# Linear attention, top-2 expert FFN, minimal GRU, cosine-routed expert FFN

A Trainium2 kernel in raw Bass, and a series of changes to it. Each change is traced through the code, then its result is given.

The kernel handles 32 tiles of 128 tokens, eight sequences of four tiles, with one instruction stream per engine ordered by counting semaphores. Layer-normalised tiles are transposed and projected to query, key and value; feature pairs pass through four `ex` slots filled by Activation and emptied by Pool or Vector. Causal linear attention forms products within a tile by a triangular matmul and carries a running state across the tiles of a sequence in `bank[5]`. Tokens are then scattered by expert into blocks, gathered, passed through the expert matmuls and scattered back as results. A second layer runs a gated recurrence and a second set of experts, and the sums are stored from `x`.

## The inputs

The reference program's inputs, by name, type and shape:

~~~text
L0_attn_x: float32 [8, 512, 128]
L0_attn_Wqkv: float32 [384, 128]
L0_attn_bqkv: float32 [384]
L0_attn_Wout: float32 [128, 128]
L0_attn_bout: float32 [128]
L0_attn_gamma: float32 [128]
L0_attn_beta: float32 [128]
L0_ffn_gate_w: float32 [8, 128]
L0_ffn_gate_up_w: float32 [8, 1024, 128]
L0_ffn_down_w: float32 [8, 128, 512]
L1_attn_Wz: float32 [2, 128, 128]
L1_attn_bz: float32 [2, 128]
L1_attn_Wh: float32 [2, 128, 128]
L1_attn_bh: float32 [2, 128]
L1_ffn_Wp: float32 [128, 128]
L1_ffn_sim_matrix: float32 [8, 128]
L1_ffn_temperature: float32 []
L1_ffn_W1: float32 [8, 128, 512]
L1_ffn_b1: float32 [8, 512]
L1_ffn_W2: float32 [8, 512, 128]
L1_ffn_b2: float32 [8, 128]
~~~

## The kernel

This version passes the check below. Parts that the changes do not touch are left out, as marked.

~~~python
import concourse.bass as bass
from concourse import mybir
from concourse.alu_op_type import AluOpType as ALU
from contextlib import ExitStack
P = 128
B, S, D = 8, 512, 128
NT = B * S // P
TPS = S // P
H, HE = 16, 8
E, F = 8, 512
FC = F // P
NBLK = 2 * NT + E
ROW = D + 2
TAG, WGT = D, D + 1
FEAT_EPS = 1e-4
LN_EPS = 1e-5
NORM_EPS = 1e-12
LOADS = 4
TPL = NT // LOADS
NXG, NXT, NYB = 8, 3, 4
NEXP = 8
BIG = 3.0e38
EARLY, SHARE = 3, 4
FEAT_POOL = 12
O_FROM = 8
ROUTE_STEPS = 60
class Chain:
    def __init__(self, engine, sem):
        self.engine, self.sem, self.n = engine, sem, 0
    def add(self, ins):
        ins.then_inc(self.sem, 1)
        self.n += 1
    def wait(self):
        self.engine.wait_ge(self.sem, self.n)
    def link(self, ins):
        self.add(ins)
        self.wait()
def after(engine, sem, n):
    if n > 0:
        engine.wait_ge(sem, n)
def build(nc, x_d, wqkv_d, bqkv_d, wout_d, bout_d, gamma_d, beta_d, gatew_d, gu_d, dw_d,
          wz_d, bz_d, wh_d, bh_d, wp_d, sim_d, temp_d, w1_d, b1_d, w2_d, b2_d, list0_d, list1_d, res_d, out_d):
    fp32, bf16 = mybir.dt.float32, mybir.dt.bfloat16
    i32, u32 = mybir.dt.int32, mybir.dt.uint32
    ACT = mybir.ActivationFunctionType
    AX = mybir.AxisListType
    ctx = ExitStack()
    with ctx:
        def sb(name, shape, dt=fp32):
            return ctx.enter_context(nc.sbuf_tensor(name, shape, dt))
        def sem(name):
            return ctx.enter_context(nc.semaphore(name))
        def sems(name, n=2):
            return [sem(f"{name}{k}") for k in range(n)]
        x = sb("x", [P, NT * D])
        xn = sb("xn", [P, NT * ROW])
        xnT = sb("xnT", [P, NT * P])
        attn_o = xnT
        gu = sb("gu", [P, E * 2 * F])
        dw = sb("dw", [P, E * FC * D])
# ... lines 61 to 69 left out
        ident = sb("ident", [P, P])
        ones = sb("ones", [P, NT * E])
        tri = sb("tri", [P, P])
        smask = sb("smask", [P, P + H])
# ... lines 74 to 108 left out
        bex = [sb(f"bex{l}", [1, NBLK], i32) for l in range(2)]
        def part(a, at, size, n):
            return [a[:, at + k * size:at + (k + 1) * size] for k in range(n)]
        rt = part(tmp, 0, NT * E, 8)
        NEX = 4
        QKV_BANKS = (2, 6)
# ... lines 115 to 132 left out
        def col(a, k):
            return a.rearrange("p (t r) -> p t r", r=ROW)[:, :, k]
        NG = gu.shape[1] // ROW
        FILL = [(gu[:, 0:NG * ROW], 0, NG), (dw[:, 0:(NBLK - NG) * ROW], NG, NBLK - NG)]
        ps = ctx.enter_context(nc.psum_tensor("ps", [P, 8 * 512], fp32))
# ... lines 138 to 175 left out
        SMALL = [(wqkv, wqkv_d), (wout, wout_d), (gatew, gatew_d), (wz, wz_d), (wh, wh_d), (wps[:, 0:D], wp_d),
                 (boutr, bout_d), (bzh[:, 0:2], bz_d), (bzh[:, 2:4], bh_d), (sim, sim_d)]
        BCAST = [(bqkvb, bqkv_d), (gammab, gamma_d), (betab, beta_d), (tempb, temp_d), (b2b, b2_d)]
        NSMALL = 16 * (len(SMALL) + len(BCAST))
# ... lines 180 to 182 left out
        lists = [list0_d, list1_d]
        def group(a, k, n=TPL):
            return a[:, k * n * D:(k + 1) * n * D].rearrange("p (t d) -> p t d", d=D)
        def heads(a, n=HE):
            return a.rearrange("p (h c) -> p h c", c=n)
        def qkv(t, k):
            return big[:, (3 * t + k) * D:(3 * t + k + 1) * D]
        def by_pool(t):
            return t >= EARLY and t % SHARE != SHARE - 1
        def outers(t):
            return sum(by_pool(i) == by_pool(t) for i in range(t + 1))
        def outer(engine, t):
            after(engine, tri_psum, t - 2)
            return engine.tensor_tensor(out=kvx[t % 3].rearrange("p (h f e) -> p h f e", h=H, f=HE),
                                        in0=heads(qkv(t, 2)).unsqueeze(3).to_broadcast([P, H, HE, HE]),
                                        in1=heads(qkv(t, 1)).unsqueeze(2).to_broadcast([P, H, HE, HE]), op=ALU.mult)
# ... lines 199 to 204 left out
        def _(sp):
            for k in range(LOADS):
                sp.dma_start(group(x, k), x_rows[:, k * TPL:(k + 1) * TPL, :]).then_inc(x_in[k], 16)
            sp.wait_ge(small_in, NSMALL)
            sp.wait_ge(fill_ready, len(FILL))
# ... lines 210 to 231 left out
            def load_results(l):
                n = (l + 1) * NBLK
                for s in range(NYB):
                    sp.wait_ge(y_out[s], 16 * n // NYB)
                if l == 0:
                    sp.wait_ge(y_psum, n)
                else:
                    sp.wait_ge(x_added, LOADS)
                for k in range(LOADS):
                    for p in range(2):
                        sp.dma_start(group(y[p], k), res_rows[:, p * NT + k * TPL:p * NT + (k + 1) * TPL, :])\
                            .then_inc(y_in[l][k], 16)
# ... lines 244 to 249 left out
            for k in range(LOADS):
                sp.wait_ge(out_ready, k + 1)
                sp.dma_start(out_rows[:, k * TPL:(k + 1) * TPL, :], group(x, k)).then_inc(stored, 16)
            sp.wait_ge(stored, 16 * LOADS)
        @block.gpsimd
        def _(pool):
# ... lines 256 to 263 left out
            def select(t, pattern, base, mult, op, value):
                c.add(pool.affine_select(out=t, in_=t, compare_op=op, fill=value, base=base, pattern=pattern,
                                         channel_multiplier=mult))
# ... lines 267 to 281 left out
            def tag(l, k):
                if 2 * l + k:
                    pool.wait_ge(listed[2 * l + k - 1], 16 * NT)
                c.link(pool.iota(col(xn[:].bitcast(i32), TAG), [[P, NT]], base=k * NT * P, channel_multiplier=1))
                if k == 0:
                    pool.wait_ge(weights_ready, l + 1)
                c.link(pool.tensor_copy(col(xn[:], WGT), wgt[k][:]))
            def scatter(l, i):
                k, t = i // NT, i % NT
                if t == 0:
                    tag(l, k)
                if i == 0:
                    pool.wait_ge(dest_ready, l + 1)
                    pool.wait_ge(xn_dve, (l + 1) * NT // 2)
                    pool.wait_ge(xn_act, (l + 1) * NT // 2)
                    pool.wait_ge(list_filled[l], 16 * len(FILL))
                pool.indirect_dma_start(lists[l], bass.IndirectOffsetOnAxis(ap=dst[l][k][:, t:t + 1], axis=0),
                                        xn[:, t * ROW:(t + 1) * ROW], None).then_inc(listed[2 * l + k], 16)
            def put_result(n):
                pool.wait_ge(y_ready, n + 1)
                pool.indirect_dma_start(res_d, bass.IndirectOffsetOnAxis(ap=xg[n % NXG][:, TAG:TAG + 1].bitcast(u32), axis=0),
                                        yb[n % NYB], None).then_inc(y_out[n % NYB], 16)
            for u in range(FEAT_POOL):
                qk = big[:, 2 * u * 3 * D:(2 * u + 2) * 3 * D].rearrange("p (t c) -> p t c", t=2)[:, :, 0:2 * D]
                pool.wait_ge(feat_max, u + 1)
                c.link(pool.tensor_scalar(ex[u % NEX], ex[u % NEX], 1.0, None, ALU.min))
                pool.tensor_tensor(out=qk, in0=ex[u % NEX].rearrange("p (t c) -> p t c", t=2), in1=qk, op=ALU.add)\
                    .then_inc(feat_ready, 1)
            pool.wait_ge(feat_ready, FEAT_POOL)
            pool.wait_ge(feat_dve, NT // 2 - FEAT_POOL)
            pool.wait_ge(blocks_ready, 1)
            for t in range(NT):
# ... lines 314 to 330 left out
            def sum_results(l):
                for k in range(LOADS):
                    pool.wait_ge(y_in[l][k], 32)
                    pool.tensor_tensor(out=group(y[0], k), in0=group(y[0], k), in1=group(y[1], k), op=ALU.add)\
                        .then_inc(y_summed, 1)
# ... lines 336 to 342 left out
        def _(pe):
# ... lines 344 to 346 left out
            def cols(j, n=P):
                return slice(j * n, (j + 1) * n)
            def to_channels(l):
                for g in range(B + 1):
                    if g < B:
                        n = l * B + g
                        pe.wait_ge(xn_dve, (n + 1) * TPS // 2)
                        pe.wait_ge(xn_act, (n + 1) * TPS // 2)
                        after(pe, xT_ready, n - 1)
                        for j in range(TPS):
                            t = g * TPS + j
                            ins = xpose(bank[g % 2][:, cols(j)], xn[:, t * ROW:t * ROW + D], ident[:])
                        ins.then_inc(xT_psum, 1)
                    if g > 0:
                        yield g - 1
            def to_qkv(u):
                after(pe, qkv_biased, u - 1)
                for k in range(2):
                    t = 2 * u + k
                    ins = mm(bank[QKV_BANKS[u % 2] + k][:, 0:3 * D], xnT[:, cols(t)], wqkv[:], start=True, stop=True)
                ins.then_inc(qkv_psum, 1)
            for g in to_channels(0):
                pe.wait_ge(xT_ready, g + 1)
                for j in range(TPS):
                    t = g * TPS + j
                    ins = mm(bank[4][:, cols(t, E)], xnT[:, cols(t)], gatew[:], start=True, stop=True)
                ins.then_inc(scored, 1)
                to_qkv(g)
            def ranks(l):
                pe.wait_ge(picks_ready, l + 1)
                mm(bank[5][:, 0:256], upper16[:], m16[:], start=True, stop=True)
                mm(bank[5][:, 256:512], ones16[:], m16[:], start=True, stop=True).then_inc(ranks_psum, 1)
            for u in range(B, NT // 2):
                if u == B + 4:
                    ranks(0)
                to_qkv(u)
            pe.wait_ge(simn_ready, 1)
            xpose(bank[0][:, 0:E], sim[:], ident[0:E, 0:E])
            xpose(bank[0][:, P:2 * P], wps[:, 0:D], ident[:]).then_inc(simT_psum, 1)
            pe.wait_ge(simT_ready, 1)
            mm(bank[0][:, 0:E], wpT[:], simT[:], start=True, stop=True).then_inc(simT_psum, 1)
            pe.wait_ge(simT_ready, 2)
            def running(t):
                pair = 2 * (t % 2)
                if by_pool(t):
                    pe.wait_ge(kvx_pool, outers(t))
                else:
                    pe.wait_ge(kvx_ready, outers(t))
                after(pe, prod_ready, t - 1)
                mm(bank[pair], tri[:], kvx[t % 3][:, 0:512], start=True, stop=True)
                mm(bank[pair + 1], tri[:], kvx[t % 3][:, 512:1024], start=True, stop=True).then_inc(tri_psum, 1)
            def ksums(t):
                if t % TPS == 0:
                    after(pe, kq_ready, t // TPS)
                mm(bank[6][:, cols(t % TPS)], tri[:], qkv(t, 1), start=True, stop=True).then_inc(ksum_psum, 1)
            def update(t):
                g, j = t // TPS, t % TPS
                after(pe, state_ready, g * (TPS - 1) + j)
                mm(bank[5][:, 0:P], qkv(t, 1), qkv(t, 2), start=(j == 0), stop=True, skip_group_check=True)
                mm(bank[5][:, P:P + H], qkv(t, 1), ones[:, 0:H], start=False, stop=True,
                   skip_group_check=True).then_inc(state_psum, 1)
            def across(g):
                pe.wait_ge(state_ready, (g + 1) * (TPS - 1))
                pe.wait_ge(qT_ready, g + 1)
                after(pe, sums_ready, g)
                for j in range(1, TPS):
                    lhs = qT[g % 2][:, cols(j)]
                    mm(bank[7][:, cols(j)], lhs, stt[j - 1][:, 0:P], start=True, stop=True)
                    ins = mm(bank[7][:, cols(j, H)], lhs, stt[j - 1][:, P:P + H], start=True, stop=True)
                ins.then_inc(inter_psum, 1)
            def xpose_out(g):
                pe.wait_ge(att_ready, g + 1)
                pe.wait_ge(qT_ready, g + 1)
                for j in range(TPS):
                    ins = xpose(bank[4][:, cols(j)], att[:, cols(j)], ident[:])
                ins.then_inc(aT_psum, 1)
            def project(g):
                pe.wait_ge(aT_ready, g + 1)
                for j in range(TPS):
                    mm(bank[4][:, cols(j)], ones[0:1, 0:P], boutr[:], start=True, stop=False)
                    ins = mm(bank[4][:, cols(j)], aT[:, cols(j)], wout[:], start=False, stop=True)
                ins.then_inc(o_psum, 1)
            def xpose_q(g):
                if g:
                    pe.wait_ge(o_ready, g)
                else:
                    pe.wait_ge(picks_ready, 1)
                for j in range(TPS):
                    ins = xpose(bank[4][:, cols(j)], qkv(g * TPS + j, 0), ident[:])
                ins.then_inc(qT_psum, 1)
            for g in range(B):
                t = g * TPS
                running(t)
                if g:
                    across(g - 1)
                else:
                    pe.wait_ge(dest_ready, 1)
                update(t)
# ... lines 445 to 459 left out
            def ffn(l):
                wa, wb, wid = (gu, dw[:], 2 * F) if l == 0 else (w1, w2, F)
                first = l * NBLK
                def load_xpose(n):
                    pe.wait_ge(xg_in[n % NXG], 16 * (n // NXG + 1))
                    after(pe, xgT_ready, n)
                    xpose(bank[6][:, cols(n % NXT)], xg[n % NXG][:, 0:D], ident[:]).then_inc(xgT_psum, 1)
                def expert(n):
                    return pe.value_load(bex[l][0:1, n - first:n - first + 1], min_val=0, max_val=E - 1)
                def up(n, e):
                    pe.wait_ge(xgT_ready, n + 1)
                    after(pe, pre_ready if l else act_ready, n - first - 1)
                    mm(bank[n % 2], xgT[n % NXT], wa[:, bass.ds(e * wid, F)], start=True, stop=True).then_inc(gate_psum, 1)
                    if l == 0:
                        after(pe, h_ready, n - 1)
                        mm(bank[2 + n % 2], xgT[n % NXT], wa[:, bass.ds(e * wid + F, F)], start=True, stop=True)\
                            .then_inc(up_psum, 1)
                def down(n, e):
                    pe.wait_ge(hT_ready, n + 1)
                    after(pe, y_ready, n)
                    for fc in range(FC):
                        ins = mm(bank[7][:, cols(n % 2)], hT[n % 2][:, cols(fc)],
                                 wb[:, bass.ds(e * FC * D + fc * D, D)], start=(fc == 0), stop=(fc == FC - 1))
                    ins.then_inc(y_psum, 1)
                def xpose_h(n):
                    pe.wait_ge(h_ready, n + 1)
                    after(pe, hT_ready, n)
                    for fc in range(FC):
                        ins = xpose(bank[5][:, cols(fc)], fh[n % 2][:, cols(fc)], ident[:])
                    ins.then_inc(hT_psum, 1)
# ... lines 490 to 493 left out
                for b in range(NBLK + 2):
# ... lines 495 to 506 left out
                    if 1 <= b <= NBLK:
                        xpose_h(n - 1)
                    if l == 0 and b == 1:
                        project(B - 1)
                    if b + 1 < NBLK:
# ... lines 512 to 516 left out
            for g in to_channels(1):
                pe.wait_ge(xT_ready, B + g + 1)
                after(pe, proj_ready, g - 1)
                for j in range(TPS):
                    at = (2 + 2 * (g % 2)) * 512 + j * 256
                    ins = mm(ps[:, at:at + D + E], xnT[:, cols(g * TPS + j)], wps[:], start=True, stop=True)
                ins.then_inc(proj_psum, 1)
            def gru(l, g):
                n = 2 * g + l if g else l
                s = l
                after(pe, gru_scan, order.index((l, g - 1)) + 1 if g else 0)
                if l:
                    pe.wait_ge(gru_scan, order.index((0, g)) + 1)
                rhs = xnT[:, cols(g, S)] if l == 0 else gh1[g % 2]
                mm(bank[2 * s], wz[:, cols(l)], rhs, start=True, stop=True)
                mm(bank[2 * s + 1], wh[:, cols(l)], rhs, start=True, stop=True).then_inc(gru_psum, 1)
            def gru_out(g):
                pe.wait_ge(gru_scan, order.index((1, g)) + 1)
                after(pe, gruT_added, g)
                for j in range(TPS):
                    ins = xpose(bank[7][:, cols(j)], gh2[g % 2][:, cols(j)], ident[:])
                ins.then_inc(gruT_psum, 1)
            gru(0, 0)
            ranks(1)
            gru(0, 1)
            for g in range(B):
                gru(1, g)
                if g + 2 < B:
                    gru(0, g + 2)
                gru_out(g)
            pe.wait_ge(w2_in, 16 * 3 * E)
            pe.wait_ge(gruT_added, B)
            pe.wait_ge(dest_ready, 2)
            ffn(1)
        @block.scalar
        def _(act):
            fn = nc.scalar.activation
            for to, src in SMALL:
                act.dma_start(to[:], src).then_inc(small_in, 16)
            for to, src in BCAST:
                act.dma_start(to[:], src.partition_broadcast(P)).then_inc(small_in, 16)
            def normalise(l, t):
                fn(xn[:, t * ROW:t * ROW + D], x[:, t * D:(t + 1) * D], ACT.Identity, bias=ln[:, 2 * NT + t:2 * NT + t + 1],
                   scale=ln[:, NT + t:NT + t + 1]).then_inc(xn_act, 1)
            def exponentials(u):
                act.wait_ge(qkv_biased, u + 1)
                after(act, feat_ready, u - NEX + 1)
                qk = big[:, 2 * u * 3 * D:(2 * u + 2) * 3 * D].rearrange("p (t c) -> p t c", t=2)[:, :, 0:2 * D]
                fn(ex[u % NEX].rearrange("p (t c) -> p t c", t=2), qk, ACT.Exp).then_inc(feat_exp, 1)
            LAG = 4
            def tokens(l):
                def root(k):
                    act.wait_ge(var_ready, (LOADS + 1) * l + k + 1)
                    c8 = slice(3 * NT + k * TPL, 3 * NT + (k + 1) * TPL)
                    d8 = slice(4 * NT + k * TPL, 4 * NT + (k + 1) * TPL)
                    fn(ln[:, d8], ln[:, c8], ACT.Sqrt).then_inc(sqrt_ready, 1)
                def normalise_group(k):
                    act.wait_ge(rstd_ready, (LOADS + 1) * l + k + 1)
                    for t in range(k * TPL + 1, (k + 1) * TPL, 2):
                        normalise(l, t)
                def evict_group(k):
                    for g in range(k * TPL // TPS, (k + 1) * TPL // TPS):
                        act.wait_ge(xT_psum, l * B + g + 1)
                        fn(xnT[:, g * S:(g + 1) * S], bank[g % 2], ACT.Copy).then_inc(xT_ready, 1)
                        if l == 0 and g >= LAG:
                            exponentials(g - LAG)
                        if l == 1:
                            act.wait_ge(proj_psum, g + 1)
                            after(act, proj_read, g - 1)
                            at = (2 + 2 * (g % 2)) * 512
                            pj = ps[:, at:at + 1024].rearrange("p (j c) -> p j c", j=TPS)
                            fn(sq[g % 2].rearrange("p (j c) -> p j c", j=TPS), pj[:, :, 0:D], ACT.Square)
                            fn(lg[:, g * TPS * E:(g + 1) * TPS * E].rearrange("p (j e) -> p j e", j=TPS),
                               pj[:, :, D:D + E], ACT.Copy).then_inc(proj_ready, 1)
                root(0)
                root(1)
                if l:
                    for p in range(2):
                        act.wait_ge(listed[p], 16 * NT)
                for k in range(LOADS):
                    normalise_group(k)
                    if l == 0 and k == LOADS - 1:
                        act.wait_ge(sim_sq, 1)
                        fn(simn[:, 1:2], simn[:, 0:1], ACT.Sqrt).then_inc(sim_root, 1)
                    if k + 2 < LOADS:
                        root(k + 2)
                    if k:
                        evict_group(k - 1)
                evict_group(LOADS - 1)
            def gap_exps(l):
                act.wait_ge(gap_ready, l + 1)
                fn(rs[5][:], rs[4][:], ACT.Exp).then_inc(gap_exp, 1)
            act.wait_ge(var_ready, 1)
            tokens(0)
            for u in range(B - LAG, NT // 2):
                exponentials(u)
                if u == B + 1:
                    gap_exps(0)
            def evict_aT(g):
                act.wait_ge(aT_psum, g + 1)
                fn(aT, bank[4], ACT.Copy).then_inc(aT_ready, 1)
            def evict_o(g):
                act.wait_ge(o_psum, g + 1)
                fn(attn_o[:, g * S:(g + 1) * S], bank[4], ACT.Copy).then_inc(o_ready, 1)
            for g in range(B):
                if g:
                    evict_aT(g - 1)
                    evict_o(g - 1)
                act.wait_ge(qT_psum, g + 1)
                fn(qT[g % 2], bank[4], ACT.Copy).then_inc(qT_ready, 1)
            def ffn(l):
                first = l * NBLK
                def evict_x(n):
                    act.wait_ge(xgT_psum, n + 1)
                    after(act, gate_psum if l else up_psum, n - NXT + 1)
                    fn(xgT[n % NXT], bank[6][:, (n % NXT) * P:(n % NXT + 1) * P], ACT.Copy).then_inc(xgT_ready, 1)
                def evict_h(n):
                    act.wait_ge(hT_psum, n + 1)
                    after(act, y_psum, n - 1)
                    fn(hT[n % 2], bank[5], ACT.Copy).then_inc(hT_ready, 1)
                evict_x(first)
                evict_x(first + 1)
                for b in range(NBLK):
                    n = first + b
                    if l == 0:
                        act.wait_ge(gate_psum, n + 1)
                        after(act, h_ready, n - 1)
                        fn(fa[n % 2], bank[n % 2], ACT.Gelu).then_inc(act_ready, 1)
                        if b == 4:
                            act.wait_ge(var_ready, LOADS + 1)
                            fn(ln[:, 4 * NT:5 * NT], ln[:, 3 * NT:4 * NT], ACT.Sqrt).then_inc(sqrt_ready, 1)
                        if O_FROM <= b < O_FROM + NT:
                            t0 = b - O_FROM
                            if t0 == 0:
                                act.wait_ge(rstd_ready, LOADS + 1)
                            fn(attn_o[:, t0 * D:(t0 + 1) * D], attn_o[:, t0 * D:(t0 + 1) * D], ACT.Identity,
                               bias=ln[:, 2 * NT + t0:2 * NT + t0 + 1], scale=ln[:, NT + t0:NT + t0 + 1]).then_inc(o_normed, 1)
                    else:
                        act.wait_ge(pre_ready, b + 1)
                        after(act, hT_psum, n - 1)
                        fn(fh[n % 2], fa[n % 2], ACT.Gelu).then_inc(h_ready, 1)
                    if b + 2 < NBLK:
                        evict_x(n + 2)
                    if l == 0 and b < 2:
                        (evict_aT, evict_o)[b](B - 1)
                    if l and b:
# ... lines 663 to 666 left out
            tokens(1)
            act.wait_ge(norms_ready, 1)
            fn(rs[2][:], rs[0][:], ACT.Sqrt).then_inc(sqrt_ready, 1)
            gap_exps(1)
            for n, (l, g) in enumerate(order):
                act.wait_ge(gru_psum, n + 1)
                s = g % 2
                last = max([k for k in range(n) if order[k][1] % 2 == s], default=-1)
                after(act, gru_scan, last + 1)
                fn(ga[s], bank[2 * l], ACT.Sigmoid, bias=bzh2[:, l:l + 1], scale=-1.0)
                fn(gz[s], bank[2 * l], ACT.Sigmoid, bias=bzh[:, l:l + 1])
                fn(gs[s], bank[2 * l + 1], ACT.Sigmoid, bias=bzh[:, 2 + l:3 + l]).then_inc(gru_act, 1)
            ffn(1)
        @block.vector
        def _(dve):
            v = nc.vector
            c = Chain(dve, dve_step)
            def three(a, n=E):
                return a.rearrange("p (t e) -> p t e", e=n)
            def variances(stats, k0, k1):
                st6 = stats[:, k0 * 6:k1 * 6].rearrange("p (t k) -> p t k", k=6)
                mean, var, a, b2, m2 = (ln[:, k * NT + k0:k * NT + k1] for k in (0, 3, 5, 6, 7))
                c.add(v.tensor_tensor(out=a, in0=st6[:, :, 1], in1=st6[:, :, 4], op=ALU.add))
                c.add(v.tensor_tensor(out=b2, in0=st6[:, :, 1], in1=st6[:, :, 4], op=ALU.subtract))
                c.link(v.tensor_tensor(out=m2, in0=st6[:, :, 2], in1=st6[:, :, 5], op=ALU.add))
                c.add(v.tensor_scalar(mean, a, 0.5, None, ALU.mult))
                c.link(v.tensor_tensor(out=b2, in0=b2, in1=b2, op=ALU.mult))
                c.link(v.scalar_tensor_tensor(out=m2, in0=b2, scalar=D / 4.0, in1=m2, op0=ALU.mult, op1=ALU.add))
                v.tensor_scalar(var, m2, 1.0 / D, LN_EPS, ALU.mult, ALU.add).then_inc(var_ready, 1)
            def inverse_root(r, root, value, t):
                c.link(v.reciprocal(r, root))
                c.link(v.tensor_tensor(out=t, in0=r, in1=r, op=ALU.mult))
                c.link(v.tensor_tensor(out=t, in0=t, in1=value, op=ALU.mult))
                c.link(v.tensor_scalar(t, t, -0.5, 1.5, ALU.mult, ALU.add))
                c.link(v.tensor_tensor(out=r, in0=r, in1=t, op=ALU.mult))
            def rstds(k0, k1):
                mean, rstd, shift, var, root, t = (ln[:, k * NT + k0:k * NT + k1] for k in (0, 1, 2, 3, 4, 5))
                inverse_root(rstd, root, var, t)
                v.scalar_tensor_tensor(out=shift, in0=mean, scalar=-1.0, in1=rstd, op0=ALU.mult, op1=ALU.mult)\
                    .then_inc(rstd_ready, 1)
            def moments(k):
                for t in range(k * TPL, (k + 1) * TPL):
                    c.add(v.bn_stats(st[:, t * 6:(t + 1) * 6], x[:, t * D:(t + 1) * D]))
                c.wait()
                variances(st, k * TPL, (k + 1) * TPL)
            def normalise(l, k):
                dve.wait_ge(sqrt_ready, (LOADS + 1) * l + k + 1)
                rstds(k * TPL, (k + 1) * TPL)
                dve.wait_ge(rstd_ready, (LOADS + 1) * l + k + 1)
                for t in range(k * TPL, (k + 1) * TPL, 2):
                    v.tensor_scalar(xn[:, t * ROW:t * ROW + D], x[:, t * D:(t + 1) * D], ln[:, t:t + 1],
                                    ln[:, NT + t:NT + t + 1], ALU.subtract, ALU.mult).then_inc(xn_dve, 1)
            def route(l):
                eq_, cand, oh1, L2, oh2, tot, scan, dest = rt
                def per_tile(a):
                    return a[:].unsqueeze(2).to_broadcast([P, NT, E])
# ... lines 723 to 735 left out
                yield v.tensor_copy(tot, bank[5][:, 256:512])
                yield v.tensor_tensor_scan(out=scan, data0=ones[:], data1=tot, initial=0.0, op0=ALU.mult, op1=ALU.add)
                ends = scan.rearrange("p (e t) -> p e t", e=E)
                yield v.tensor_copy(r9[:, 1:E + 1], ends[:, :, NT - 1])
                yield v.tensor_tensor(out=r8[0][:], in0=r9[:, 1:E + 1], in1=r9[:, 0:E], op=ALU.subtract)
                yield v.tensor_scalar(r8i[0][:], r8[0][:], float(P - 1), None, ALU.add)
                sh = P.bit_length() - 1
                yield v.tensor_scalar(r8i[1][:], r8i[0][:], sh, sh, ALU.logical_shift_right, ALU.logical_shift_left)
                yield v.tensor_copy(r8[1][:], r8i[1][:])
                yield v.tensor_tensor_scan(out=r8[2][:], data0=ones[:, 0:E], data1=r8[1][:], initial=0.0,
                                            op0=ALU.mult, op1=ALU.add)
                yield v.tensor_tensor(out=r8[3][:], in0=r8[2][:], in1=r8[1][:], op=ALU.subtract)
                yield v.tensor_tensor(out=r8[4][:], in0=r8[3][:], in1=r9[:, 0:E], op=ALU.subtract)
                dve.wait_ge(gap_exp, l + 1)
                yield v.tensor_scalar(rs[6][:], rs[5][:], 1.0, None, ALU.add)
                yield v.reciprocal(wgt[0][:], rs[6][:])
                v.tensor_tensor(out=wgt[1][:], in0=rs[5][:], in1=wgt[0][:], op=ALU.mult).then_inc(weights_ready, 1)
# ... lines 753 to 756 left out
                for k, oh in enumerate((oh1, oh2)):
# ... lines 758 to 760 left out
                    ins = v.tensor_copy(dst[l][k][:], rs[7][:])
                    if k:
                        ins.then_inc(dest_ready, 1)
                    else:
                        yield ins
                cmpb = sto[0:1, :]
                yield v.tensor_tensor(out=three(cmpb), in0=blk_start[:].unsqueeze(2).to_broadcast([1, NBLK, E]),
                                       in1=r8[2][0:1, :].unsqueeze(1).to_broadcast([1, NBLK, E]), op=ALU.is_ge)
                yield v.tensor_reduce(out=bexf[:], in_=three(cmpb), axis=AX.X, op=ALU.add)
                v.tensor_scalar(bex[l][:], bexf[:], float(E - 1), None, ALU.min).then_inc(blocks_ready, 1)
            def advance(steps, n=1):
                for _ in range(n):
                    c.wait()
                    ins = next(steps, None)
                    if ins is not None:
                        c.add(ins)
            for k in range(LOADS):
                dve.wait_ge(x_in[k], 16)
                moments(k)
                if k:
                    normalise(0, k - 1)
            normalise(0, LOADS - 1)
            dve.wait_ge(small_in, NSMALL)
            c.add(v.tensor_scalar(bzh2[:, 0:2], bzh[:, 0:2], -1.0, None, ALU.mult))
            c.add(v.tensor_scalar(bzh2[:, 2:4], bzh[:, 2:4], 0.5, None, ALU.add))
            c.add(v.reciprocal(rtemp[:], tempb[:]))
            simsq = tmp[0:E, S:S + D]
            c.link(v.tensor_tensor(out=simsq, in0=sim[:], in1=sim[:], op=ALU.mult))
            c.link(v.tensor_reduce(out=simn[:, 3:4], in_=simsq, axis=AX.X, op=ALU.add))
            v.tensor_scalar(simn[:, 0:1], simn[:, 3:4], NORM_EPS * NORM_EPS, None, ALU.max).then_inc(sim_sq, 1)
            dve.wait_ge(sim_root, 1)
            inverse_root(simn[:, 2:3], simn[:, 1:2], simn[:, 0:1], simn[:, 3:4])
            v.tensor_scalar(sim[:], sim[:], simn[:, 2:3], None, ALU.mult).then_inc(simn_ready, 1)
            def bias(u):
                dve.wait_ge(qkv_psum, u + 1)
                pair = QKV_BANKS[u % 2]
                v.tensor_tensor(out=big[:, 2 * u * 3 * D:(2 * u + 2) * 3 * D].rearrange("p (t c) -> p t c", t=2),
                                in0=ps[:, pair * 512:(pair + 2) * 512].rearrange("p (t c) -> p t c", t=2)[:, :, 0:3 * D],
                                in1=bqkvb[:].unsqueeze(1).to_broadcast([P, 2, 3 * D]), op=ALU.add).then_inc(qkv_biased, 1)
            steps = route(0)
            bias(0)
            for u in range(NT // 2):
                if u + 1 < NT // 2:
                    bias(u + 1)
                if u == B:
                    dve.wait_ge(scored, B)
                    dve.wait_ge(consts_ready, 1)
                    c.add(v.tensor_copy(lg[:], bank[4][:, 0:NT * E]))
                if u >= B:
                    advance(steps)
                qk = big[:, 2 * u * 3 * D:(2 * u + 2) * 3 * D].rearrange("p (t c) -> p t c", t=2)[:, :, 0:2 * D]
                dve.wait_ge(feat_exp, u + 1)
                ins = v.tensor_scalar(qk, qk, FEAT_EPS, FEAT_EPS, ALU.add, ALU.max).then_inc(feat_max, 1)
                if u >= B:
                    advance(steps, 3)
                if u >= FEAT_POOL:
                    dve.wait_ge(feat_max, u + 1)
                    v.scalar_tensor_tensor(out=qk, in0=ex[u % NEX].rearrange("p (t c) -> p t c", t=2), scalar=1.0, in1=qk,
                                           op0=ALU.min, op1=ALU.add).then_inc(feat_dve, 1)
                if u >= B:
                    advance(steps, 2)
            advance(steps, ROUTE_STEPS - 6 * (NT // 2 - B))
            dve.wait_ge(simT_psum, 1)
            v.tensor_copy(simT[:], bank[0][:, 0:E])
            v.tensor_copy(wpT[:], bank[0][:, P:2 * P]).then_inc(simT_ready, 1)
            dve.wait_ge(simT_psum, 2)
            v.tensor_copy(wps[:, D:D + E], bank[0][:, 0:E]).then_inc(simT_ready, 1)
            dve.wait_ge(feat_ready, FEAT_POOL)
            dve.wait_ge(feat_dve, NT // 2 - FEAT_POOL)
            def query(t):
                pair = 2 * (t % 2)
                dve.wait_ge(tri_psum, t + 1)
                v.tensor_tensor(out=pr[t % 2].rearrange("p (h f e) -> p h f e", h=H, f=HE),
                                in0=ps[:, pair * 512:(pair + 2) * 512].rearrange("p (h f e) -> p h f e", h=H, f=HE),
                                in1=heads(qkv(t, 0)).unsqueeze(2).to_broadcast([P, H, HE, HE]),
                                op=ALU.mult).then_inc(prod_ready, 1)
            def reduce(t):
                g, j = t // TPS, t % TPS
                dve.wait_ge(prod_ready, t + 1)
                c.add(v.tensor_reduce(out=red[g % 2][:, j * D:(j + 1) * D], in_=heads(pr[t % 2]), axis=AX.X, op=ALU.add))
            def mask(t):
                g, j = t // TPS, t % TPS
                dve.wait_ge(state_psum, g * (TPS - 1) + j + 1)
                v.tensor_tensor(out=stt[j], in0=bank[5][:, 0:P + H], in1=smask[:], op=ALU.mult).then_inc(state_ready, 1)
            def k_sums(g):
                dve.wait_ge(ksum_psum, (g + 1) * TPS)
                qs = big[:, 3 * g * S:3 * (g + 1) * S].rearrange("p (t c) -> p t c", t=TPS)[:, :, 0:D]
                v.tensor_tensor(out=kq.rearrange("p (t c) -> p t c", t=TPS), in0=bank[6].rearrange("p (t c) -> p t c", t=TPS),
                                in1=qs, op=ALU.mult).then_inc(kq_ready, 1)
                dve.wait_ge(kq_ready, g + 1)
                c.add(v.tensor_reduce(out=dred, in_=heads(kq), axis=AX.X, op=ALU.add))
            def divide(g):
# ... lines 853 to 858 left out
                dve.wait_ge(sums_ready, g + 1)
                c.link(v.tensor_scalar(rden, dred, FEAT_EPS * HE ** 0.5, None, ALU.add))
                c.link(v.reciprocal(rden, rden))
                after(dve, aT_psum, g)
                v.tensor_tensor(out=heads(att), in0=heads(r), in1=rden.unsqueeze(2).to_broadcast([P, TPS * H, HE]),
                                op=ALU.mult).then_inc(att_ready, 1)
            def stats(g):
                dve.wait_ge(o_ready, g + 1)
                for t in range(g * TPS, (g + 1) * TPS):
                    c.add(v.bn_stats(sto[:, t * 6:(t + 1) * 6], attn_o[:, t * D:(t + 1) * D]))
# ... lines 869 to 885 left out
            def ffn(l):
                first = l * NBLK
                e = {}
                def load_expert(n):
                    e[n] = dve.value_load(bex[l][0:1, n - first:n - first + 1], min_val=0, max_val=E - 1)
                def hidden(n):
                    if l == 0:
                        dve.wait_ge(up_psum, n + 1)
                        dve.wait_ge(act_ready, n + 1)
                        after(dve, hT_psum, n - 1)
                        v.tensor_tensor(out=fh[n % 2], in0=bank[2 + n % 2], in1=fa[n % 2], op=ALU.mult)\
                            .then_inc(h_ready, 1)
                    else:
                        dve.wait_ge(gate_psum, n + 1)
                        after(dve, h_ready, n - 1)
                        v.tensor_tensor(out=fa[n % 2], in0=bank[n % 2], in1=b1b[:, bass.ds(e[n] * F, F)], op=ALU.add)\
                            .then_inc(pre_ready, 1)
                def evict_h(n):
                    dve.wait_ge(hT_psum, n + 1)
                    after(dve, y_psum, n - 1)
                    v.tensor_copy(hT[n % 2], bank[5]).then_inc(hT_ready, 1)
                def evict_y(n):
                    dve.wait_ge(y_psum, n + 1)
                    if n >= NYB:
                        dve.wait_ge(y_out[n % NYB], 16 * (n // NYB))
                    src = bank[7][:, (n % 2) * P:(n % 2 + 1) * P]
                    if l:
                        c.link(v.tensor_tensor(out=yb[n % NYB], in0=src, in1=b2b[:, bass.ds(e.pop(n) * D, D)], op=ALU.add))
                        src = yb[n % NYB]
                    v.tensor_scalar(yb[n % NYB], src, xg[n % NXG][:, WGT:WGT + 1], None, ALU.mult).then_inc(y_ready, 1)
                if l:
                    dve.wait_ge(blocks_ready, 2)
                    load_expert(first)
                for b in range(NBLK + 2):
# ... lines 920 to 930 left out
                    if l == 0 and b == 5:
                        dve.wait_ge(sqrt_ready, LOADS + 1)
                        rstds(0, NT)
                    if l and b + 1 < NBLK:
                        load_expert(n + 1)
            ffn(0)
            def add_results(n):
                k = n % LOADS
                dve.wait_ge(y_summed, n + 1)
                xk = x[:, k * TPL * D:(k + 1) * TPL * D]
                return v.tensor_tensor(out=xk, in0=xk, in1=y[0][:, k * TPL * D:(k + 1) * TPL * D], op=ALU.add)
            def square_sums(g):
                dve.wait_ge(proj_ready, g + 1)
                v.tensor_reduce(out=rs[7][:, g * TPS:(g + 1) * TPS], in_=heads(sq[g % 2], D), axis=AX.X, op=ALU.add)\
                    .then_inc(proj_read, 1)
            dve.wait_ge(attn_added, B)
            for k in range(LOADS):
# ... lines 948 to 956 left out
            for g in range(B):
                square_sums(g)
            dve.wait_ge(proj_read, B)
            v.tensor_scalar(rs[0][:], rs[7][:], NORM_EPS * NORM_EPS, None, ALU.max).then_inc(norms_ready, 1)
            dve.wait_ge(norms_ready, 1)
            dve.wait_ge(sqrt_ready, 2 * LOADS + 2)
            inverse_root(rs[1][:], rs[2][:], rs[0][:], rs[3][:])
            c.link(v.tensor_scalar(rs[3][:], rs[1][:], rtemp[:], None, ALU.mult))
# ... lines 965 to 967 left out
            def gru_add(g):
                dve.wait_ge(gruT_psum, g + 1)
                v.tensor_tensor(out=x[:, g * S:(g + 1) * S], in0=x[:, g * S:(g + 1) * S], in1=bank[7], op=ALU.add)\
                    .then_inc(gruT_added, 1)
# ... lines 972 to 989 left out
            for k in range(LOADS):
                add_results(LOADS + k).then_inc(out_ready, 1)
def kernel(**inputs):
    import numpy as _np
# ... lines 994 to 1016 left out
    for name, v in laid.items():
        v = _np.ascontiguousarray(v)
        arrays[f"in_{name}"] = v
        args.append(nc.dram_tensor(f"in_{name}", v.shape, _mybir.dt.from_np(v.dtype), kind="ExternalInput").ap())
    f32 = _mybir.dt.float32
    for l in range(2):
        args.append(nc.dram_tensor(f"sorted_tokens{l}", (NBLK * P, ROW), f32, kind="Internal").ap())
    args.append(nc.dram_tensor("results", ((2 * NT + NBLK) * P, D), f32, kind="Internal").ap())
    args.append(nc.dram_tensor("out", (B, S, D), f32, kind="ExternalOutput").ap())
# ... lines 1026 to 1028 left out
~~~

## The check

Each version is built for the chip and then run in the instruction-level simulator with its race detector on. The run must end, and the outputs must be finite and agree with the reference within bounds. A version can fail by a data race (a PSUM bank conflict among them), a semaphore race, a deadlock, NaN or inf, wrong values, a read of memory that it has not written, or a refusal by the build. The simulator fills memory that was never written with NaN and refuses most reads of bytes that still belong to an earlier tile.

## Change 1, to the kernel above

~~~diff
--- before.py
+++ after.py
@@ -21,7 +21,7 @@
 NEXP = 8
 BIG = 3.0e38
 EARLY, SHARE = 3, 4
-FEAT_POOL = 12
+FEAT_POOL = 8
 O_FROM = 8
 ROUTE_STEPS = 60
 class Chain:
@@ -574,20 +574,23 @@
                     act.wait_ge(rstd_ready, (LOADS + 1) * l + k + 1)
                     for t in range(k * TPL + 1, (k + 1) * TPL, 2):
                         normalise(l, t)
-                def evict_group(k):
-                    for g in range(k * TPL // TPS, (k + 1) * TPL // TPS):
-                        act.wait_ge(xT_psum, l * B + g + 1)
-                        fn(xnT[:, g * S:(g + 1) * S], bank[g % 2], ACT.Copy).then_inc(xT_ready, 1)
-                        if l == 0 and g >= LAG:
-                            exponentials(g - LAG)
-                        if l == 1:
-                            act.wait_ge(proj_psum, g + 1)
-                            after(act, proj_read, g - 1)
-                            at = (2 + 2 * (g % 2)) * 512
-                            pj = ps[:, at:at + 1024].rearrange("p (j c) -> p j c", j=TPS)
-                            fn(sq[g % 2].rearrange("p (j c) -> p j c", j=TPS), pj[:, :, 0:D], ACT.Square)
-                            fn(lg[:, g * TPS * E:(g + 1) * TPS * E].rearrange("p (j e) -> p j e", j=TPS),
-                               pj[:, :, D:D + E], ACT.Copy).then_inc(proj_ready, 1)
+                def evict_xT(g):
+                    act.wait_ge(xT_psum, l * B + g + 1)
+                    fn(xnT[:, g * S:(g + 1) * S], bank[g % 2], ACT.Copy).then_inc(xT_ready, 1)
+                def evict_projection(g):
+                    act.wait_ge(proj_psum, g + 1)
+                    after(act, proj_read, g - 1)
+                    at = (2 + 2 * (g % 2)) * 512
+                    pj = ps[:, at:at + 1024].rearrange("p (j c) -> p j c", j=TPS)
+                    fn(sq[g % 2].rearrange("p (j c) -> p j c", j=TPS), pj[:, :, 0:D], ACT.Square)
+                    fn(lg[:, g * TPS * E:(g + 1) * TPS * E].rearrange("p (j e) -> p j e", j=TPS),
+                       pj[:, :, D:D + E], ACT.Copy).then_inc(proj_ready, 1)
+                def evict_sequence(g):
+                    evict_xT(g)
+                    if l == 0 and g >= LAG:
+                        exponentials(g - LAG)
+                    if l == 1 and g:
+                        evict_projection(g - 1)
                 root(0)
                 root(1)
                 if l:
@@ -598,11 +601,16 @@
                     if l == 0 and k == LOADS - 1:
                         act.wait_ge(sim_sq, 1)
                         fn(simn[:, 1:2], simn[:, 0:1], ACT.Sqrt).then_inc(sim_root, 1)
+                    if k:
+                        evict_sequence(2 * k - 2)
                     if k + 2 < LOADS:
                         root(k + 2)
                     if k:
-                        evict_group(k - 1)
-                evict_group(LOADS - 1)
+                        evict_sequence(2 * k - 1)
+                for g in (B - 2, B - 1):
+                    evict_sequence(g)
+                if l:
+                    evict_projection(B - 1)
             def gap_exps(l):
                 act.wait_ge(gap_ready, l + 1)
                 fn(rs[5][:], rs[4][:], ACT.Exp).then_inc(gap_exp, 1)
@@ -788,9 +796,6 @@
             c.link(v.tensor_tensor(out=simsq, in0=sim[:], in1=sim[:], op=ALU.mult))
             c.link(v.tensor_reduce(out=simn[:, 3:4], in_=simsq, axis=AX.X, op=ALU.add))
             v.tensor_scalar(simn[:, 0:1], simn[:, 3:4], NORM_EPS * NORM_EPS, None, ALU.max).then_inc(sim_sq, 1)
-            dve.wait_ge(sim_root, 1)
-            inverse_root(simn[:, 2:3], simn[:, 1:2], simn[:, 0:1], simn[:, 3:4])
-            v.tensor_scalar(sim[:], sim[:], simn[:, 2:3], None, ALU.mult).then_inc(simn_ready, 1)
             def bias(u):
                 dve.wait_ge(qkv_psum, u + 1)
                 pair = QKV_BANKS[u % 2]
@@ -802,6 +807,10 @@
             for u in range(NT // 2):
                 if u + 1 < NT // 2:
                     bias(u + 1)
+                if u == B - 1:
+                    dve.wait_ge(sim_root, 1)
+                    inverse_root(simn[:, 2:3], simn[:, 1:2], simn[:, 0:1], simn[:, 3:4])
+                    v.tensor_scalar(sim[:], sim[:], simn[:, 2:3], None, ALU.mult).then_inc(simn_ready, 1)
                 if u == B:
                     dve.wait_ge(scored, B)
                     dve.wait_ge(consts_ready, 1)
~~~

The change lowers `FEAT_POOL` to 8, splits `evict_group` into per-sequence steps with each projection evicted one sequence later, and moves the `simn` normalisation into the feature loop. Two things are to be checked: whether `to_channels(1)` and the delayed `evict_projection` can always advance each other through `xT_ready` and `proj_ready`, and whether every count of `feat_ready` awaited in `exponentials` is reached.

`to_channels(1)` transposes sequence g once `xT_ready` shows eviction g - 2, and yields g - 1 for projection after that. Activation's order is xT 0, xT 1, projection 0, xT 2, projection 1, up to xT 7, projection 6, projection 7. Projecting g needs xT g and projection eviction g - 2, both placed before projection eviction g. Each step depends only on earlier ones, so this place holds.

Pool's loop `for u in range(FEAT_POOL)` adds one to `feat_ready` per pass, eight in all. `exponentials(u)` awaits `u - NEX + 1` with `NEX = 4`: `u` of 11 asks for 8, and `u` of 12 asks for 9.

Activation stops there with `feat_exp` at 12. Vector has added to `feat_dve` for `u` of 8 to 11, four times, and at `u` of 12 awaits `feat_exp` 13. Pool has left its loop and awaits `feat_dve` at `NT // 2 - FEAT_POOL`, eight, and sees four. The Tensor engine awaits `simT_ready`, which Vector raises after its loop. None of the four can move.

Verdict: it deadlocks.

Result: the version deadlocked.

~~~text
DeadlockException: Deadlock detected!
simulate(): machine quiescent with 22 timeline(s) still parked — deadlock:
  core 0 I-11698: parked on SemWait { wait: SyncWait { sync_type: semaphore, id: 147, ant_name: Some("feat_ready"), wait_mode: sem_ge_imm, wait_value: Some(9), wait_reg: None }, receive_overhead_ns: 8 }
  core 0 I-11700: parked on DeviceAcquire { device: Engine { engine: Activation, component: WAIT_STAGE }, role: OTHER, parts: DeviceParts { mask: 65535, mode: 0 } }
  core 0 I-13314: parked on SemWait { wait: SyncWait { sync_type: semaphore, id: 146, ant_name: Some("feat_exp"), wait_mode: sem_ge_imm, wait_value: Some(13), wait_reg: None }, receive_overhead_ns: 7 }
  core 0 I-13316: parked on DeviceAcquire { device: Engine { engine: DVE, component: WAIT_STAGE }, role: OTHER, parts: DeviceParts { mask: 65535, mode: 0 } }
[cut]
~~~

## Change 2, to the kernel above

~~~diff
--- before.py
+++ after.py
@@ -21,7 +21,7 @@
 NEXP = 8
 BIG = 3.0e38
 EARLY, SHARE = 3, 4
-FEAT_POOL = 12
+FEAT_POOL = 8
 O_FROM = 8
 ROUTE_STEPS = 60
 class Chain:
@@ -560,7 +560,10 @@
                    scale=ln[:, NT + t:NT + t + 1]).then_inc(xn_act, 1)
             def exponentials(u):
                 act.wait_ge(qkv_biased, u + 1)
-                after(act, feat_ready, u - NEX + 1)
+                if u - NEX < FEAT_POOL:
+                    after(act, feat_ready, u - NEX + 1)
+                else:
+                    act.wait_ge(feat_dve, u - NEX - FEAT_POOL + 1)
                 qk = big[:, 2 * u * 3 * D:(2 * u + 2) * 3 * D].rearrange("p (t c) -> p t c", t=2)[:, :, 0:2 * D]
                 fn(ex[u % NEX].rearrange("p (t c) -> p t c", t=2), qk, ACT.Exp).then_inc(feat_exp, 1)
             LAG = 4
@@ -574,20 +577,23 @@
                     act.wait_ge(rstd_ready, (LOADS + 1) * l + k + 1)
                     for t in range(k * TPL + 1, (k + 1) * TPL, 2):
                         normalise(l, t)
-                def evict_group(k):
-                    for g in range(k * TPL // TPS, (k + 1) * TPL // TPS):
-                        act.wait_ge(xT_psum, l * B + g + 1)
-                        fn(xnT[:, g * S:(g + 1) * S], bank[g % 2], ACT.Copy).then_inc(xT_ready, 1)
-                        if l == 0 and g >= LAG:
-                            exponentials(g - LAG)
-                        if l == 1:
-                            act.wait_ge(proj_psum, g + 1)
-                            after(act, proj_read, g - 1)
-                            at = (2 + 2 * (g % 2)) * 512
-                            pj = ps[:, at:at + 1024].rearrange("p (j c) -> p j c", j=TPS)
-                            fn(sq[g % 2].rearrange("p (j c) -> p j c", j=TPS), pj[:, :, 0:D], ACT.Square)
-                            fn(lg[:, g * TPS * E:(g + 1) * TPS * E].rearrange("p (j e) -> p j e", j=TPS),
-                               pj[:, :, D:D + E], ACT.Copy).then_inc(proj_ready, 1)
+                def evict_xT(g):
+                    act.wait_ge(xT_psum, l * B + g + 1)
+                    fn(xnT[:, g * S:(g + 1) * S], bank[g % 2], ACT.Copy).then_inc(xT_ready, 1)
+                def evict_projection(g):
+                    act.wait_ge(proj_psum, g + 1)
+                    after(act, proj_read, g - 1)
+                    at = (2 + 2 * (g % 2)) * 512
+                    pj = ps[:, at:at + 1024].rearrange("p (j c) -> p j c", j=TPS)
+                    fn(sq[g % 2].rearrange("p (j c) -> p j c", j=TPS), pj[:, :, 0:D], ACT.Square)
+                    fn(lg[:, g * TPS * E:(g + 1) * TPS * E].rearrange("p (j e) -> p j e", j=TPS),
+                       pj[:, :, D:D + E], ACT.Copy).then_inc(proj_ready, 1)
+                def evict_sequence(g):
+                    evict_xT(g)
+                    if l == 0 and g >= LAG:
+                        exponentials(g - LAG)
+                    if l == 1 and g:
+                        evict_projection(g - 1)
                 root(0)
                 root(1)
                 if l:
@@ -598,11 +604,16 @@
                     if l == 0 and k == LOADS - 1:
                         act.wait_ge(sim_sq, 1)
                         fn(simn[:, 1:2], simn[:, 0:1], ACT.Sqrt).then_inc(sim_root, 1)
+                    if k:
+                        evict_sequence(2 * k - 2)
                     if k + 2 < LOADS:
                         root(k + 2)
                     if k:
-                        evict_group(k - 1)
-                evict_group(LOADS - 1)
+                        evict_sequence(2 * k - 1)
+                for g in (B - 2, B - 1):
+                    evict_sequence(g)
+                if l:
+                    evict_projection(B - 1)
             def gap_exps(l):
                 act.wait_ge(gap_ready, l + 1)
                 fn(rs[5][:], rs[4][:], ACT.Exp).then_inc(gap_exp, 1)
@@ -788,9 +799,6 @@
             c.link(v.tensor_tensor(out=simsq, in0=sim[:], in1=sim[:], op=ALU.mult))
             c.link(v.tensor_reduce(out=simn[:, 3:4], in_=simsq, axis=AX.X, op=ALU.add))
             v.tensor_scalar(simn[:, 0:1], simn[:, 3:4], NORM_EPS * NORM_EPS, None, ALU.max).then_inc(sim_sq, 1)
-            dve.wait_ge(sim_root, 1)
-            inverse_root(simn[:, 2:3], simn[:, 1:2], simn[:, 0:1], simn[:, 3:4])
-            v.tensor_scalar(sim[:], sim[:], simn[:, 2:3], None, ALU.mult).then_inc(simn_ready, 1)
             def bias(u):
                 dve.wait_ge(qkv_psum, u + 1)
                 pair = QKV_BANKS[u % 2]
@@ -802,6 +810,10 @@
             for u in range(NT // 2):
                 if u + 1 < NT // 2:
                     bias(u + 1)
+                if u == B - 1:
+                    dve.wait_ge(sim_root, 1)
+                    inverse_root(simn[:, 2:3], simn[:, 1:2], simn[:, 0:1], simn[:, 3:4])
+                    v.tensor_scalar(sim[:], sim[:], simn[:, 2:3], None, ALU.mult).then_inc(simn_ready, 1)
                 if u == B:
                     dve.wait_ge(scored, B)
                     dve.wait_ge(consts_ready, 1)
~~~

The change lowers `FEAT_POOL` to 8, has `exponentials` wait on `feat_ready` or `feat_dve`, evicts per sequence with projections one later, and moves the `simn` normalisation into the feature loop. Two things are to be checked: whether each wait in `exponentials` covers the last reader of `ex[u % NEX]`, and whether `evict_xT` and `evict_projection` run in an order that `to_channels(1)` can feed.

`exponentials(u)` refills `ex[u % NEX]`, last used by pair u - 4. Pairs 0 to 7 are read last by Pool's `tensor_tensor`, which raises `feat_ready`; pairs 8 to 15 by the `scalar_tensor_tensor` that raises `feat_dve`. For `u` of 4 to 11 the wait is `feat_ready` at 1 to 8, and Pool gives eight. For 12 to 15 it is `feat_dve` at 1 to 4, and count 1 is pair 8. By the Trainium skill's "GPSIMD Engine Reference" a Pool instruction completes when all eight cores are done, each working in order, so count n covers n pairs; Vector's queue is strict FIFO. Pair 8 needs `feat_exp` 9, whose `Exp` asks for no `feat_ready` count above 5.

`to_channels(1)` transposes g after xT eviction g - 2, then projects g - 1. Activation runs xT 0, xT 1, projection 0, xT 2, projection 1, up to projection 7. Projecting g needs xT g and projection eviction g - 2, both earlier in that order. The `sim_root` square root precedes the first `Exp`, so Vector's wait at `u == B - 1` is met.

Verdict: it passes the check.

Result: the version passed the check.

## Change 3, on top of change 2

~~~diff
--- before.py
+++ after.py
@@ -20,8 +20,8 @@
 NXG, NXT, NYB = 8, 3, 4
 NEXP = 8
 BIG = 3.0e38
-EARLY, SHARE = 3, 4
-FEAT_POOL = 8
+EARLY, SHARE = 6, 4
+FEAT_POOL = 10
 O_FROM = 8
 ROUTE_STEPS = 60
 class Chain:
@@ -560,10 +560,7 @@
                    scale=ln[:, NT + t:NT + t + 1]).then_inc(xn_act, 1)
             def exponentials(u):
                 act.wait_ge(qkv_biased, u + 1)
-                if u - NEX < FEAT_POOL:
-                    after(act, feat_ready, u - NEX + 1)
-                else:
-                    act.wait_ge(feat_dve, u - NEX - FEAT_POOL + 1)
+                after(act, feat_ready, u - NEX + 1)
                 qk = big[:, 2 * u * 3 * D:(2 * u + 2) * 3 * D].rearrange("p (t c) -> p t c", t=2)[:, :, 0:2 * D]
                 fn(ex[u % NEX].rearrange("p (t c) -> p t c", t=2), qk, ACT.Exp).then_inc(feat_exp, 1)
             LAG = 4
~~~

The change sets `EARLY` to 6 and `FEAT_POOL` to 10, and makes `exponentials` wait on `feat_ready` alone for every `u`. Two things are to be checked: whether the Pool engine's increments of `feat_ready` reach the count awaited at each `u` up to `NT // 2 - 1`, and whether the `kvx_ready` and `kvx_pool` counts awaited in `running` match the outer products each engine makes.

Pool's feature loop runs `FEAT_POOL` passes, each adding one to `feat_ready`, so the count stops at 10. `exponentials(u)` asks for `u - NEX + 1` at every `u`: 10 at `u` of 13, 11 at 14 and 12 at 15. Count 11 would stand for pair 10, but `u >= FEAT_POOL` gives that pair to Vector, which raises `feat_dve`.

Activation therefore halts before the `Exp` of pair 14, with `feat_exp` at 14. Vector has raised `feat_dve` for pairs 10 to 13, four times. In pass 14 it awaits `feat_exp` 15, which is the `Exp` Activation holds back. Pool, out of its loop, awaits `feat_dve` at `NT // 2 - FEAT_POOL`, six, and sees four, so it goes no further.

For the outer products, `running` chooses `kvx_pool` or `kvx_ready` by `by_pool(t)` and its count by `outers(t)`. The Tensor engine reaches no `running` call: before them it awaits `simT_ready` 1, which Vector raises after the feature loop it cannot leave. All four engines stand still.

Verdict: it deadlocks.

Result: the version deadlocked.

~~~text
DeadlockException: Deadlock detected!
simulate(): machine quiescent with 11 timeline(s) still parked — deadlock:
  Core 0: ACT is stuck at I-11708 (Activation, kernel.py:565): feat_ready (Sem147) is 10 and must be >= 11. Everything found on this core that adds to it has run; PL I-471 (TensorTensor, kernel.py:308) is the last in program order.
  Core 0: PL is stuck at I-474 (EventSemaphore, just before kernel.py:285): feat_dve (Sem133) is 4 and must be >= 6. DVE I-13353 (TensorScalarPtr, kernel.py:827) would add 1, but comes 3 instructions after I-13348, where DVE is stuck; 1 more instruction would add to it.
[cut]
~~~

## Change 4, on top of change 2

~~~diff
--- before.py
+++ after.py
@@ -21,7 +21,7 @@
 NEXP = 8
 BIG = 3.0e38
 EARLY, SHARE = 3, 4
-FEAT_POOL = 8
+FEAT_POOL = 12
 O_FROM = 8
 ROUTE_STEPS = 60
 class Chain:
@@ -560,10 +560,7 @@
                    scale=ln[:, NT + t:NT + t + 1]).then_inc(xn_act, 1)
             def exponentials(u):
                 act.wait_ge(qkv_biased, u + 1)
-                if u - NEX < FEAT_POOL:
-                    after(act, feat_ready, u - NEX + 1)
-                else:
-                    act.wait_ge(feat_dve, u - NEX - FEAT_POOL + 1)
+                after(act, feat_ready, u - NEX + 1)
                 qk = big[:, 2 * u * 3 * D:(2 * u + 2) * 3 * D].rearrange("p (t c) -> p t c", t=2)[:, :, 0:2 * D]
                 fn(ex[u % NEX].rearrange("p (t c) -> p t c", t=2), qk, ACT.Exp).then_inc(feat_exp, 1)
             LAG = 4
~~~

The change sets `FEAT_POOL` to 12 and replaces the two-way wait in `exponentials` with one on `feat_ready` for every `u`. Two things are to be checked: whether `feat_ready` reaches `u - NEX + 1` for every `u` up to `NT // 2 - 1`, and whether that wait alone shows that `ex[u % NEX]` has been read for the last time before the next `Exp` overwrites it.

Each pass of Pool's `for u in range(FEAT_POOL)` adds one to `feat_ready`, now 12 in all. `exponentials` asks for `u - NEX + 1`, which is 1 at `u` of 4 and 12 at `u` of 15, the last; `after` skips counts of zero or less. Pool's pair p awaits `feat_max` p + 1, Vector's pass p awaits `feat_exp` p + 1, and that `Exp` awaits `feat_ready` p - 3. Every chain steps back four pairs and ends at pairs 0 to 3, which ask for none. Vector adds four to `feat_dve`, pairs 12 to 15, the `NT // 2 - FEAT_POOL` that both engines await.

The `Exp` of pair u overwrites what pair u - 4 left, and u - 4 is at most 11, so its reader is Pool. Pool clamps `ex[u % NEX]` in place, waits through `c.link`, then reads it in the `tensor_tensor` that raises `feat_ready`. The Trainium skill's "GPSIMD Engine Reference" counts an instruction complete when all eight cores have finished it, and each core takes them in order. Slots read by Vector, pairs 12 to 15, are refilled by no later `Exp`.

Verdict: it passes the check.

Result: the version passed the check.

## Change 5, on top of change 4

~~~diff
--- before.py
+++ after.py
@@ -21,7 +21,7 @@
 NEXP = 8
 BIG = 3.0e38
 EARLY, SHARE = 3, 4
-FEAT_POOL = 12
+FEAT_POOL = 10
 O_FROM = 8
 ROUTE_STEPS = 60
 class Chain:
~~~

The change lowers `FEAT_POOL` from 12 to 10, giving two more feature pairs to the Vector engine. Two things are to be checked: whether the pairs counted by `feat_ready` and `feat_dve` still add up to what both engines await after the feature loops, and whether each `feat_ready` count awaited in `exponentials` can be reached and covers the last use of `ex[u % NEX]`.

Pool's loop covers pairs 0 to 9 and raises `feat_ready` ten times. Vector's branch `if u >= FEAT_POOL` covers pairs 10 to 15 and would raise `feat_dve` six times. Pool and Vector both await `FEAT_POOL` and `NT // 2 - FEAT_POOL`, that is 10 and 6. The sixteen pairs are divided without a gap, so the totals agree.

`exponentials(u)` has the single wait `after(act, feat_ready, u - NEX + 1)`. With `NEX = 4` it asks for 10 at `u` of 13 and 11 at `u` of 14, one more than Pool's loop gives. The slot refilled at 14 was last read by Vector for pair 10, and that read is counted in `feat_dve`.

So Activation stops before the `Exp` of pair 14 with `feat_exp` at 14. Vector, after raising `feat_dve` for pairs 10 to 13, awaits `feat_exp` 15 in pass 14. Pool has finished its ten passes and awaits `feat_dve` 6 with four given. The Tensor engine awaits `simT_ready`, which Vector raises only after the loop. No engine can release another.

Verdict: it deadlocks.

Result: the version deadlocked.

~~~text
DeadlockException: Deadlock detected!
simulate(): machine quiescent with 11 timeline(s) still parked — deadlock:
  Core 0: ACT is stuck at I-11712 (Activation, kernel.py:565): feat_ready (Sem147) is 10 and must be >= 11. Everything found on this core that adds to it has run; PL I-471 (TensorTensor, kernel.py:308) is the last in program order.
  Core 0: PL is stuck at I-474 (EventSemaphore, just before kernel.py:285): feat_dve (Sem133) is 4 and must be >= 6. DVE I-13357 (TensorScalarPtr, kernel.py:827) would add 1, but comes 3 instructions after I-13352, where DVE is stuck; 1 more instruction would add to it.
[cut]
~~~
